# A change to a kernel

A Trainium2 kernel in raw Bass for eight cores. Each change is traced through the code before it is run; then its result is given, and at the end why.

## The inputs

From the reference program:

~~~python
kernel_name = 'mk_recurrent_d1_jaxref_2048_30f04d'
~~~

The reference program's inputs, by name, type and shape, before any split over the cores:

~~~text
L0_attn_x: float32 [8, 2048, 2048]
L0_attn_Wq: float32 [2048, 2048]
L0_attn_Wk: float32 [512, 2048]
L0_attn_Wv: float32 [512, 2048]
L0_attn_Wo: float32 [2048, 2048]
L0_attn_q_norm_w: float32 [128]
L0_attn_k_norm_w: float32 [128]
L0_attn_Wrq: float32 [384, 2048]
L0_attn_Wrk: float32 [384, 2048]
L0_attn_graph_scale: float32 [12]
L0_ffn_gate_w: float32 [5632, 2048]
L0_ffn_up_w: float32 [5632, 2048]
L0_ffn_down_w: float32 [2048, 5632]
L0_ffn_gate_s: float32 [5632]
L0_ffn_up_s: float32 [5632]
L0_ffn_down_s: float32 [2048]
~~~

## The kernel

This version passes the check below. Parts that the changes do not touch are left out, as marked.

~~~python
import numpy as np
import ml_dtypes
from contextlib import ExitStack
import concourse.bass as bass
import concourse.mybir as mybir
from concourse.bass_utils import run_bass_kernel_spmd
F32 = mybir.dt.float32
BF16 = mybir.dt.bfloat16
AF = mybir.ActivationFunctionType
ALU = mybir.AluOpType
AX = mybir.AxisListType
S = 2048
E = 2048
NH = 16
NKV = 4
NGH = 12
INTER = 5632
NIC = INTER // 128
NEC = E // 128
NTT = S // 128
NG = 4
EPS_LN = 1e-5
EPS_RMS = 1e-6
INV_SQRT_D = float(1.0 / np.sqrt(128.0))
BMARGIN2 = 0.012
KB = 1024
NSLOT = 6
PIECE = 2048
P_K, P_Q, P_R, P_F = 0, 4, 20, 26
F_HALF = 2 * INTER // 128
P_F1 = P_F + 90
N_PIECE = P_F1 + F_HALF
NKU = 8
NCF = 1 + 1 + 3 + 12 + 2 * NIC
NQK = NKU + 32
NUNIT = NQK + 12
NPAIR = NQK // 2
NSTEP = NIC
NROW = NIC // 2
PRODUCTS = ("A11", "S1", "S2", "S5", "A22", "S7", "S6")
DOWN = ("M5", "M3", "M7", "M1", "M6", "M2", "M4")
DOWN_A = {"M5": 0, "M7": 1, "M1": 2, "M6": 3, "M2": 4}
DOWN_B = {"M3": 0, "M7": 1, "M1": 2, "M6": 3, "M4": 4}
DOWN_S = {"M3": 0, "M7": 1, "M6": 2, "M4": 3}
NPC = 6
NHP = 11
NSB = 5
NROW_PIECES = NIC // 4
DCOLS = NIC * 512
NGO = 4
NXW = 8
AHEAD = 5
NOS = 8
NVS = 8
VLAG = 3
NQUAD = 16 * (1 + 2 + 3 + 4)
VSUM_G = 2
def _ap(h, off, dims):
    return bass.AP(h, off, dims)
def group_of(p):
    return (1, 0, 2, 3)[p]
def quads_before(p, h):
    return 16 * sum(group_of(pp) + 1 for pp in range(p)) + h * (group_of(p) + 1)
def vector_summed(g, i):
    return g >= VSUM_G and i < g
def vector_quads_before(p, h):
    return sum(16 * group_of(pp) for pp in range(p) if group_of(pp) >= VSUM_G) + (
        h * group_of(p) if group_of(p) >= VSUM_G else 0)
def vector_heads_before(p, h):
    return sum(16 for pp in range(p) if group_of(pp) >= VSUM_G) + (
        h if group_of(p) >= VSUM_G else 0)
def vector_read(k):
    for p in range(NG):
        n = 16 * (group_of(p) + 1)
        if k < n:
            h, i = divmod(k, group_of(p) + 1)
            return vector_quads_before(p, h) + i if vector_summed(group_of(p), i) else None
        k -= n
def fill_range(p, q):
    if p == 0:
        return 0, 0
    n = 16 * (group_of(p) + 1)
    return 64 * q // n, 64 * (q + 1) // n
def fill_tile(p, q):
    a, b = fill_range(p, q)
    return 16 * (p - 1) + b // 4 - 1 if b > a and b % 4 == 0 else None
def chunks(j):
    return 4 if j < NPC - 1 else 2
def last_pair(j):
    return min(2 * j + 1, NHP - 1)
def down_a(d, k, j):
    return NPC * (5 * d + DOWN_A[DOWN[k]]) + j
def down_b(d, k, hp):
    return NHP * (5 * d + DOWN_B[DOWN[k]]) + hp
def down_s(d, k, hp):
    return NHP * (4 * d + DOWN_S[DOWN[k]]) + hp
def b22_slot(d, j):
    return j + 3 * (d % 2)
def b22_loads(d):
    return 2 * (d // 2) + 1 + d % 2
def b11_slot(j):
    return (6, 7, 8, 0, 1, 2)[j]
def b11_loads(d, j):
    return 2 * (d // 2) + (1 if j < 3 else 2)
def output_tile(n):
    d, r = n // 16, n % 16
    s = d % 2
    if r < 4:
        return d // 2, r, s + 2
    if r < 8:
        return d // 2, r, s + 2
    t, own = (r - 8) // 2, (r - 8) % 2
    return d // 2, (t if own else 4 + t), s
def build_program():
    nc = bass.Bass("TRN2", target_bir_lowering=False)
    def dram(name, shape, dt, kind="ExternalInput"):
        return nc.dram_tensor(name, shape, dt, kind=kind)
    x_h = dram("x", [S, E], F32)
    wv_h = dram("wv", [4, 128, PIECE], F32)
    wk_h = dram("wk", [NKV, 128, PIECE], F32)
    wq_h = dram("wq", [NH, 128, PIECE], F32)
    wr_h = dram("wr", [6, 128, PIECE], F32)
    wg_h = dram("wg", [NIC, 128, PIECE], F32)
    wu_h = dram("wu", [NIC, 128, PIECE], F32)
    wd_h = dram("wd", [4, 128, DCOLS], F32)
    wo_h = dram("wo", [16, 128, PIECE], F32)
    cf_h = dram("cf", [128, NCF], F32)
    downs_h = dram("downs_r", [1, E], F32)
    cb_h = dram("cb", [128, 4 * 128], BF16)
    cosf_h = dram("cosf", [128, S], F32)
    sinf_h = dram("sinf", [128, S], F32)
    y_h = dram("y", [S, E], F32, "ExternalOutput")
    spk_h = dram("sp_k", [NKV, 128, S], BF16, "Internal")
    spv_h = dram("sp_v", [128, NTT * 512], BF16, "Internal")
    sprk_h = dram("sp_rk", [3, 128, S], BF16, "Internal")
    sprq_h = dram("sp_rq", [3, 128, S], BF16, "Internal")
    sprqu_h = dram("sp_rqu", [128, S], BF16, "Internal")
    sprks_h = dram("sp_rks", [128, S], BF16, "Internal")
    spq_h = dram("sp_q", [NG, NH, 128, 512], BF16, "Internal")
    spg_h = dram("sp_g", [S, E], BF16, "Internal")
    spo_h = dram("sp_o", [16, 128, PIECE], BF16, "Internal")
    wdb_h = dram("wd_b", [4, 128, DCOLS], BF16, "Internal")
    bst_h = dram("b_st", [4, 6], F32, "Internal")
    xnh_h = dram("sp_xn", [128, NEC * 1024], BF16, "Internal")
    mst_h = dram("m_st", [4, 20], F32, "Internal")
    with ExitStack() as L0:
        sbuf = lambda n, sh, dt: L0.enter_context(nc.sbuf_tensor(n, sh, dt))
        sem = lambda n: L0.enter_context(nc.semaphore(n))
        cb = sbuf("c_b", [128, 4 * 128], BF16)
        ident, onesm, blkm, tri = (cb[:, i * 128:(i + 1) * 128] for i in range(4))
        cf = sbuf("c_f", [128, NCF], F32)
        qnw, knw, gs_cols = cf[:, 0:1], cf[:, 1:2], cf[:, 2:5]
        gates_c, ups_c = cf[:, 17:17 + NIC], cf[:, 17 + NIC:17 + 2 * NIC]
        qnw_eff = sbuf("c_qnweff", [128, 1], F32)
        gs_half = sbuf("c_gshalf", [128, 1], F32)
        gsb = sbuf("c_gsb", [128, 12], F32)
        actcst = sbuf("c_actcst", [128, 8], F32)
        lnst = sbuf("st_ln", [128, 4 * 32], F32)
        maxq2 = sbuf("st_maxq2", [128, 64], F32)
        mst = sbuf("st_m", [128, 20], F32)
        mrb = sbuf("st_mrb", [128, 80], F32)
        kv2 = sbuf("st_kv2", [128, 8], F32)
        kvm = sbuf("st_kvm", [128, 4], F32)
        rst = sbuf("st_r", [128, 12], F32)
        rm = sbuf("st_rm", [128, 6], F32)
        rbc = sbuf("st_rbc", [128, 24], F32)
        rb12 = sbuf("st_rb12", [128, 12], F32)
        bneg = sbuf("st_bneg", [128, 64], F32)
        for i, v in enumerate((EPS_LN, EPS_RMS, 1e-30, BMARGIN2)):
            nc.const_aps.register(F32, v, actcst[:, i:i + 1])
        abase = (nc.sbuf_base + 31) // 32 * 32
        arena = sbuf("arena", [128, 204 * KB // 2], BF16)
        at = lambda n, kb, sh, dt: nc.alloc_sbuf_tensor_at(n, sh, dt, offset=abase + kb * KB)
        xn = at("xn", 0, [128, NEC * S], BF16)
        ring = at("ring", 64, [128, NSLOT * PIECE], BF16)
        hfm2 = at("hfm2", 132, [128, 20 * 1024], BF16)
        sg = at("sg", 88, [128, 2 * 1024], F32)
        downs_b = at("downs_b", 88, [128, 2 * 512], F32)
        xs1 = at("xs1", 104, [128, 3 * 4096], BF16)
        xs2 = at("xs2", 176, [128, 2 * 4096], BF16)
        snap = at("snap", 128, [128, 2 * 512], F32)
        snap1 = at("snap1", 172, [128, 512], F32)
        snap2 = at("snap2", 202, [128, 512], F32)
        w52 = [at("w52_0", 192, [128, 2048], BF16), at("w52_1", 96, [128, 2048], BF16)]
        w67 = [at("w67_0", 196, [128, 2048], BF16), at("w67_1", 100, [128, 2048], BF16)]
        w1 = [at("w1_0", 200, [128, 1024], BF16), at("w1_1", 174, [128, 1024], BF16)]
        aring = at("aring", 64, [128, 3 * 2048], BF16)
        bring = at("bring", 80, [128, 4 * 1024], BF16)
        gout = at("gout", 92, [128, NGO * 512], BF16)
        c11 = at("c11", 96, [128, 4 * 512], F32)
        c22 = [at("c22_0", 128, [128, 2 * 512], F32), at("c22_1", 172, [128, 2 * 512], F32)]
        c12 = at("c12", 184, [128, 2 * 512], F32)
        bres = [at(f"bres{i}", (76, 104, 108, 112, 116, 120, 124, 176, 180)[i], [128, PIECE], BF16)
                for i in range(9)]
        bstr = at("bstr", 192, [128, NSB * 1024], BF16)
        c21 = at("c21", 202, [128, 512], F32)
        xt = at("xt", 88, [128, 4 * E], F32)
# ... lines 198 to 226 left out
        with ExitStack() as PA:
            tp = PA.enter_context(nc.psum_tensor("tp", [128, 2 * E], BF16))
            vps = PA.enter_context(nc.psum_tensor("vps", [128, 2 * 512], F32))
        with ExitStack() as PB:
            ups = PB.enter_context(nc.psum_tensor("u_ps", [128, 2 * 1024], F32))
            sps = PB.enter_context(nc.psum_tensor("u_sum", [128, 1024], F32))
            rps = PB.enter_context(nc.psum_tensor("u_rot", [128, 1024], F32))
        with ExitStack() as PC:
            fps = PC.enter_context(nc.psum_tensor("f_ps", [128, 4096], F32))
        with ExitStack() as PD:
            dps = PD.enter_context(nc.psum_tensor("d_ps", [128, 4096], F32))
        with ExitStack() as PE_:
            sc = PE_.enter_context(nc.psum_tensor("sc", [128, 4 * 512], F32))
            ops = PE_.enter_context(nc.psum_tensor("o_ps", [128, 2 * 512], F32))
            sms = PE_.enter_context(nc.psum_tensor("sm_ps", [128, 512], F32))
            wps = PE_.enter_context(nc.psum_tensor("w_ps", [128, 512], F32))
        with ExitStack() as PF:
            fin = PF.enter_context(nc.psum_tensor("fin", [128, 4096], F32))
# ... lines 245 to 268 left out
        def ring_ap(i, a, n):
            o = (i % NSLOT) * PIECE + a
            return ring[:, o:o + n]
        def piece_loaded(eng, i):
            skipped = 1 if i >= P_F1 and i % NSLOT in (0, 1) else 0
            eng.wait_ge(ringL[i % NSLOT], 16 * (i // NSLOT + 1 - skipped))
        def piece_source(i):
            if i < P_Q:
                return wk_h, i - P_K
            if i < P_R:
                return wq_h, i - P_Q
            if i < P_F:
                return wr_h, i - P_R
            j = i - (P_F if i < P_F1 else P_F1)
            return (wg_h, wu_h)[j // 2 % 2], j // 4 + NROW * (j % 2)
        def piece_used(eng, i):
            if i < P_F:
                eng.wait_ge(uM, 2 * (i + 1))
            else:
                half = 0 if i < P_F1 else 1
                j = i - (P_F1 if half else P_F)
                eng.wait_ge(fP, 7 * (NSTEP * half + j // 2) + 5)
        def o_slot(i):
            return (i % NOS) * PIECE
        def o_loaded(eng, i):
            eng.wait_ge(oL[i % NOS], 16 * (i // NOS + 1))
        def o_used(eng, i):
            ge, hq = i // 4, i % 4
            if ge >= 12 and ge < 15:
                eng.wait_ge((oT if hq == 3 else oW), (4 if hq == 3 else 12) * ge + 4 * (hq % 3) + 4)
            elif hq == 3:
                eng.wait_ge(oT, 4 * (ge + 1))
            else:
                eng.wait_ge(oW, 3 * (4 * ge + 3) + hq + 1)
        def unit(u):
            if u < NKU:
                return "k", u // 2, u % 2
            if u < NQK:
                return "q", (u - NKU) // 2, u % 2
            return "r", (u - NQK) // 2, u % 2
        def value_slot(t):
            o = t % 4 * 512
            return vst[t % NVS // 4][:, o:o + 512]
        def hidden_home(ic):
            if ic < 8:
                return xn, ic * S + 1024, S
            if ic < NROW:
                return xn, 8 * S + (ic - 8) * 1024, 1024
            j = ic - NROW
            if j < 20:
                return hfm2, j * 1024, 1024
            return xn, 8 * S + (j - 20 + 14) * 1024, 1024
        def hidden(ic, a, n):
            t, o, _ = hidden_home(ic)
            return t[:, o + a:o + a + n]
        def hidden_block(t, i, j):
            h, o, stride = hidden_home(NROW * i + 4 * j)
            return _ap(h, o + 512 * t, [[h.shape[1], 128], [stride, chunks(j)], [1, 512]])
        def b11_home(j):
            h, o, stride = hidden_home(NROW + 4 * j)
            return h, o
        def down_tokens(d, k, hp, c, t):
            j, cc = hp // 2, hp % 2 * 2 + c
            if DOWN[k] == "M3":
                return hidden(2 * hp + c, t * 128, 128)
            if DOWN[k] == "M4":
                return hidden(NROW + 2 * hp + c, 512 + t * 128, 128)
            o = down_a(d, k, j) % 3 * 2048 + cc * 512 + t * 128
            return aring[:, o:o + 128]
        def b11_rows(d, hp, n):
            j, cc = hp // 2, hp % 2 * 2
            if d % 2:
                h, o = b11_home(j)
                return _ap(h, o + cc * 1024, [[h.shape[1], 128], [1024, n], [1, 512]])
            return _ap(bres[b11_slot(j)], cc * 512, [[PIECE, 128], [512, n], [1, 512]])
        def b22_rows(d, hp, n):
            return _ap(bres[b22_slot(d, hp // 2)], hp % 2 * 1024, [[PIECE, 128], [512, n], [1, 512]])
        def stream_rows(d, k, hp, n):
            return _ap(bstr, down_s(d, k, hp) % NSB * 1024,
                       [[NSB * 1024, 128], [512, n], [1, 512]])
# ... lines 349 to 360 left out
        def down_bank(d, k, t):
            b = 4 * ((d + k) % 2) + t
            return dps[:, b * 512:(b + 1) * 512]
        def down_pair_used(eng, d, k, hp):
            q = 7 * d + k
            if hp < NHP - 1:
                eng.wait_ge(fD, 10 * q + hp + 1)
            else:
                eng.wait_ge(dT, 4 * (q + 1))
        def b22_loaded(eng, d, j):
            eng.wait_ge(bresL[b22_slot(d, j)], 16 * b22_loads(d))
        def b11_loaded(eng, d, j):
            if d % 2:
                eng.wait_ge(b11L[j], 16 * (d // 2 + 1))
            else:
                eng.wait_ge(bresL[b11_slot(j)], 16 * b11_loads(d, j))
        def stream_loaded(eng, d, k, hp):
            n = down_s(d, k, hp)
            eng.wait_ge(sL[n % NSB], 16 * (n // NSB + 1))
        def c22_tile(t):
            return c22[t // 2][:, t % 2 * 512:(t % 2 + 1) * 512]
        def c11_tile(t):
            return c11[:, t * 512:(t + 1) * 512]
        def keys(kv, j):
            o = (2 * kv + j // 8) * 2048 + j % 8 * 128
            return kvt[:, o:o + 128]
        def values(kv, j):
            o = j // 2 * 2048 + 1024 + j % 2 * 512 + kv * 128
            return kvt[:, o:o + 128]
        def gate_slot(s):
            return gws[s // 4][:, s % 4 * 512:(s % 4 + 1) * 512]
        def step_pieces(n):
            half, m = n // NSTEP, n % NSTEP
            i = (P_F, P_F1)[half] + 2 * m
            return i, i + 1
        def step_set(n):
            return n % 2
        def xsum(i):
            return (xs1, xs1, xs1, xs2, xs2)[i][:, (0, 1, 2, 0, 1)[i] * 4096:
                                                ((0, 1, 2, 0, 1)[i] + 1) * 4096]
# ... lines 401 to 411 left out
        def product_tokens(k, ec):
            name = PRODUCTS[k]
            if name == "S2":
                return xn[:, ec * S:ec * S + 512]
            if name == "S5":
                return xn[:, ec * S + 512:ec * S + 1024]
            i = {"S1": 0, "A11": 1, "A22": 2, "S6": 3, "S7": 4}[name]
            return xsum(i)[:, ec * 512:(ec + 1) * 512]
        def kv_of(h):
            return h // 4
        def load_q(eng, p, half):
            eng.dma_start(
                out=qg[half][:, :],
                in_=_ap(spq_h, (group_of(p) * NH + 8 * half) * 128 * 512,
                        [[512, 128], [128 * 512, 8], [1, 512]]),
            ).then_inc(qL[half], 16)
# ... lines 428 to 443 left out
        with nc.Block("main") as block:
            @block.gpsimd
            def _(gpsimd):
                def load_wv(i):
                    gpsimd.dma_start(
                        out=wvs[:, i * PIECE:(i + 1) * PIECE],
                        in_=_ap(wv_h, i * 128 * PIECE, [[PIECE, 128], [1, PIECE]]),
                    ).then_inc(wvL[i], 16)
                def load_piece(i):
                    src, j = piece_source(i)
                    gpsimd.dma_start(
                        out=ring_ap(i, 0, PIECE),
                        in_=_ap(src, j * 128 * PIECE, [[PIECE, 128], [1, PIECE]]),
                    ).then_inc(ringL[i % NSLOT], 16)
# ... lines 458 to 463 left out
                def cast_down(n):
                    o = n // NROW_PIECES * 128 * DCOLS + n % NROW_PIECES * PIECE
                    gpsimd.dma_start(
                        out=_ap(wdb_h, o, [[DCOLS, 128], [1, PIECE]]),
                        in_=_ap(wd_h, o, [[DCOLS, 128], [1, PIECE]]),
                    ).then_inc(wC, 16)
                def cast_output(n):
                    o = n * 128 * PIECE
                    gpsimd.dma_start(
                        out=_ap(spo_h, o, [[PIECE, 128], [1, PIECE]]),
                        in_=_ap(wo_h, o, [[PIECE, 128], [1, PIECE]]),
                    ).then_inc(oC, 16)
                def down_source(d, i, h, j):
                    o = (d % 2 + 2 * h) * 128 * DCOLS + (NROW * i + 4 * j) * 512
                    return _ap(wdb_h, o, [[DCOLS, 128], [512, chunks(j)], [1, 512]])
# ... lines 479 to 575 left out
            def _(sync):
                def store_v(t):
                    sync.wait_ge(vE, t + 1)
                    sync.dma_start(
                        out=_ap(spv_h, t * 512, [[NTT * 512, 128], [1, 512]]),
                        in_=value_slot(t),
                    ).then_inc(vS[t % NVS], 16)
                def load_x(t):
                    sync.dma_start(
                        out=xt[:, (t % 4) * E:(t % 4 + 1) * E],
                        in_=_ap(x_h, t * 128 * E, [[E, 128], [1, E]]),
                    ).then_inc(xL[t % 4], 16)
# ... lines 588 to 649 left out
                def store_g(n):
                    hh, t, e = output_tile(n)
                    sync.wait_ge(gE, n + 1)
                    sync.dma_start(
                        out=_ap(spg_h, (hh * 8 + t) * 128 * E + e * 512, [[E, 128], [1, 512]]),
                        in_=gout[:, (n % NGO) * 512:(n % NGO + 1) * 512],
                    ).then_inc(gS[n % NGO], 16)
                def load_downs(d):
                    if d % 2 == 0:
                        sync.wait_ge(fH, NIC * (d // 2 + 1))
                    else:
                        sync.wait_ge(dO, 16 * d)
                    sync.dma_start(
                        out=downs_b[:, :],
                        in_=_ap(downs_h, d % 2 * 512, [[0, 128], [1024, 2], [1, 512]])
                    ).then_inc(iD, 16)
                def load_x_quadrant(out, t, e):
                    sync.dma_start(
                        out=out,
                        in_=_ap(xnh_h, 8 * e * 1024 + 512 * t,
                                [[NEC * 1024, 128], [1024, 8], [1, 512]]),
                    ).then_inc(xnL, 16)
# ... lines 672 to 681 left out
                def load_keys():
                    for kv in range(NKV):
                        sync.dma_start(
                            out=_ap(kvt, 2 * kv * 2048, [[8 * 2048, 128], [2048, 2], [1, 1024]]),
                            in_=_ap(spk_h, kv * 128 * S, [[S, 128], [1024, 2], [1, 1024]]),
                        ).then_inc(kL, 16)
# ... lines 688 to 737 left out
                for p in range(NG):
                    n = group_of(p) + 1
                    for q in range(16 * n):
# ... lines 741 to 748 left out
                        i = fill_tile(p, q)
                        if i is not None:
                            store_y(i)
                for i in range(48, 64):
# ... lines 753 to 756 left out
            def _(tensor):
# ... lines 758 to 810 left out
                def norm_relation(v):
                    po = (v % 2) * 1024
                    tensor.wait_ge(uSq, v + 1)
                    tensor.wait_ge(uX, NPAIR + v - NQK)
                    for q in range(2):
                        mm = tensor.matmul(
                            rps[:, q * 512:(q + 1) * 512], blkm,
                            usq[:, po + q * 512:po + (q + 1) * 512], start=True, stop=True)
                    mm.then_inc(uNS, 1)
# ... lines 820 to 921 left out
                    for d in (2 * half, 2 * half + 1):
                        for k in range(7):
                            down_product(d, k)
                def scores(p, h, i, k):
                    kv = kv_of(h)
                    g = group_of(p)
                    cols = [128 * c if i == g else 0 for c in range(4)]
                    outs = []
                    for c in range(4):
                        o0 = c * 512 + (cols[c] if c % 2 == 0 else 0)
                        outs.append(sc[:, o0:o0 + 512 - cols[c]])
                    def banks_free(a):
                        if k == 0:
                            tensor.wait_ge(dV, 60 + 12 + 2 * a + 2)
                        else:
                            tensor.wait_ge(eEx, 2 * (k - 1) + a + 1)
                    def pair_relation(c):
                        a = c % 2
                        kc = h * 1024 + (2 * i + c // 2) * 128
                        tensor.matmul(
                            outs[c], rks[64 * a:64 * a + 64, kc:kc + 128],
                            rqs[p % 2][64 * a:64 * a + 64, h * 512 + cols[c]:(h + 1) * 512],
                            start=True, stop=False)
                    def strip_relation(c):
                        kc = (h - 4) * 512 + i * 128
                        mm = tensor.matmul(
                            outs[c], rkn[32 * c:32 * c + 32, kc:kc + 128],
                            rqn[p % 2][32 * c:32 * c + 32, (h - 4) * 512 + cols[c]:(h - 3) * 512],
                            start=(c >= 2), stop=(c < 2))
                        if c == 1:
                            mm.then_inc(eC, 1)
                    def product(c):
                        j = 4 * i + c
                        strip = 4 <= h < NGH
                        mm = tensor.matmul(
                            outs[c],
                            keys(kv, j),
                            qg[h // 8][:, h % 8 * 512 + cols[c]:(h % 8 + 1) * 512],
                            start=(h >= NGH or (strip and c < 2)), stop=not (strip and c < 2))
                        if c == 3 or (c == 1 and not strip):
                            mm.then_inc(eC, 1)
                    banks_free(0)
                    if h < 4:
                        pair_relation(0)
                        pair_relation(1)
                    product(0)
                    product(1)
                    banks_free(1)
                    if h < 4:
                        pair_relation(2)
                        pair_relation(3)
                    elif h < NGH:
                        for c in range(4):
                            strip_relation(c)
                    product(2)
                    product(3)
                def weighted_values(p, h, i, k):
                    g = group_of(p)
                    x = 16 * p + h
                    kv = kv_of(h)
                    slot = (k % 3) * 2048
                    for c in range(4):
                        if i == 0 and c == 0:
                            if x < 2:
                                tensor.wait_ge(dV, 60 + 16 + x + 1)
                            else:
                                tensor.wait_ge(eNo, x - 1)
                        if c % 2 == 0:
                            if i == g:
                                tensor.wait_ge(eTr, 2 * x + c // 2 + 1)
                            else:
                                tensor.wait_ge(eEx, 2 * k + c // 2 + 1)
                        n0 = 128 * c if i == g else 0
                        off = slot + ((0, 512, 1024, 1280)[c] if i == g else 512 * c)
                        j = 4 * i + c
                        mm = tensor.matmul(
                            ops[:, (x % 2) * 512 + n0:(x % 2 + 1) * 512],
                            values(kv, j),
                            pt[:, off:off + 512 - n0],
                            start=(j == 0), stop=(j == 4 * g + 3))
                    if vector_summed(g, i):
                        mm.then_inc(eQ, 1)
                        return
                    first = i == g if g >= VSUM_G else i == 0
                    if first:
                        if x == 0:
                            tensor.wait_ge(dV, 79)
                        else:
                            tensor.wait_ge(eSc, x)
                    for c in range(4):
                        n0 = 128 * c if i == g else 0
                        off = slot + ((0, 512, 1024, 1280)[c] if i == g else 512 * c)
                        mm = tensor.matmul(
                            sms[:, n0:512], onesm, pt[:, off:off + 512 - n0],
                            start=(first and c == 0),
                            stop=(i == g and c == 3 and g < VSUM_G))
                    mm.then_inc(eQ, 1)
                def vector_sums(p, h):
                    x = 16 * p + h
                    tensor.wait_ge(eHl, vector_heads_before(p, h) + 1)
                    for w in range(2):
                        mm = tensor.matmul(
                            sms[:, :], onesm,
                            hilo[:, (x % 2) * 1024 + w * 512:(x % 2) * 1024 + (w + 1) * 512],
                            start=False, stop=(w == 1))
                    mm.then_inc(eSm, 1)
                def project(p, e, t, hq, out):
                    i = 16 * p + e * 4 + hq
                    if t == 0:
                        o_loaded(tensor, i)
                    if e == 0 and t == 0:
                        tensor.wait_ge(eNo, 16 * p + 4 * hq + 4)
                    for hi in range(4):
                        h = 4 * hq + hi
                        lo = (p % 2) * NH * 512 + h * 512 + t * 128
                        mm = tensor.matmul(
                            out, ob[:, lo:lo + 128],
                            oring[:, o_slot(i) + hi * 512:o_slot(i) + (hi + 1) * 512],
                            start=(h == 0), stop=(h == NH - 1))
                    mm.then_inc(oT if hq == 3 else oW, 1)
                tensor.wait_ge(kL, 16 * 53)
                pending = None
                unsummed = None
                k = 0
                for p in range(NG):
                    n_i = group_of(p) + 1
                    tensor.wait_ge(rL[p % 2], 16 * 12 * (p // 2 + 1))
                    for h in range(NH):
                        if h % 8 == 0:
                            tensor.wait_ge(qL[h // 8], 16 * (p + 1))
                        for i in range(n_i):
                            scores(p, h, i, k)
                            if unsummed is not None:
                                vector_sums(*unsummed)
                                unsummed = None
                            if pending is not None:
                                weighted_values(*pending)
                                if (pending[2] == group_of(pending[0])
                                        and group_of(pending[0]) >= VSUM_G):
                                    unsummed = pending[:2]
                            pending = (p, h, i, k)
                            k += 1
                            for w in range(*fill_range(p, h * n_i + i)):
                                n = 16 * (p - 1) + w // 4
                                if w % 4 == 0:
                                    if n == 0:
                                        tensor.wait_ge(dV, 80)
                                    else:
                                        tensor.wait_ge(oV, n)
                                project(p - 1, w // 16, w // 4 % 4, w % 4, wps[:, :])
                weighted_values(*pending)
                vector_sums(NG - 1, NH - 1)
                for e in range(4):
                    order = [(hq, t) for hq in range(4) for t in range(4)]
                    if e == 3:
                        order = [(hq, t) for t in range(4) for hq in range(4)]
                    for hq, t in order:
                        if hq == 0:
                            if e == 0 and t % 2 == 0:
                                tensor.wait_ge(eEx, 2 * (NQUAD - 1) + t // 2 + 1)
                            elif e == 1 and t < 2:
                                tensor.wait_ge(eNo, 63 + t)
                            elif e == 1:
                                tensor.wait_ge((eSc, oV)[t - 2], (64, 48)[t - 2])
                            elif e >= 2:
                                tensor.wait_ge(oV, 48 + 4 * (e - 2) + t + 1)
                        bank = 4 * (e % 2) + t
                        project(3, e, t, hq, fin[:, bank * 512:(bank + 1) * 512])
            @block.scalar
            def _(scalar):
                scalar.wait_ge(cst, 1)
                def evac_v(t):
                    scalar.wait_ge(vM, t + 1)
                    if t >= NVS:
                        scalar.wait_ge(vS[t % NVS], 16 * (t // NVS))
                    scalar.copy(value_slot(t), vps[:, (t % 2) * 512:(t % 2 + 1) * 512]).then_inc(vE, 1)
                def evac_t(t):
                    scalar.wait_ge(aT, t + 1)
                    scalar.copy(
                        _ap(xn, t * 128, [[NEC * S, 128], [S, NEC], [1, 128]]),
                        _ap(tp, (t % 2) * E, [[2 * E, 128], [128, NEC], [1, 128]]),
                    ).then_inc(aE, 1)
                def inverse_std(t):
                    o = (t % 4) * 32
                    scalar.wait_ge(aS, t + 1)
                    scalar.activation(lnst[:, o + 26:o + 27], lnst[:, o + 25:o + 26], AF.Ln,
                                      bias=EPS_LN)
                    scalar.drain()
                    scalar.activation(lnst[:, o + 27:o + 28], lnst[:, o + 26:o + 27], AF.Exp,
                                      scale=-0.5).then_inc(aR, 1)
                scalar.activation(lnst[:, 126:127], actcst[:, 2:3], AF.Ln)
                inverse_std(0)
                inverse_std(1)
                for t in range(NTT):
                    evac_t(t)
                    if t + 2 < NTT:
                        inverse_std(t + 2)
                    if t >= VLAG:
                        evac_v(t - VLAG)
                for t in range(NTT - VLAG, NTT):
                    evac_v(t)
                for u in range(NUNIT):
                    kind, oc, hh = unit(u)
                    po = (u % 2) * 1024
                    scalar.wait_ge(uM, u + 1)
                    if u >= 2:
                        if u - 2 < NQK:
                            scalar.wait_ge(uSm, u - 1)
                        else:
                            scalar.wait_ge(uNS, NPAIR + u - 1 - NQK)
                    scalar.activation(usq[:, po:po + 1024], ups[:, po:po + 1024],
                                      AF.Square).then_inc(uSq, 1)
                    if kind == "r":
                        continue
                    scalar.wait_ge(uSm, u + 1)
                    scalar.activation(uln[:, :], sps[:, :], AF.Ln, bias=EPS_RMS,
                                      scale=1.0 / 128.0).then_inc(uLn, 1)
                    scalar.drain()
                    if u >= 2:
                        scalar.wait_ge(uH, u - 1)
                    scalar.activation(urs[:, po:po + 1024], uln[:, :], AF.Exp,
                                      scale=-0.5).then_inc(uRs, 1)
                    scalar.wait_ge(uH, u + 1)
                    if u >= 2:
                        scalar.wait_ge(uNS, u // 2)
                    scalar.activation(usq2[:, po:po + 1024], uhat[:, po:po + 1024],
                                      AF.Square).then_inc(uN, 1)
                def bounds():
                    scalar.wait_ge(bD, 1)
                    scalar.activation(maxq2[:, :], maxq2[:, :], AF.Ln, bias=1e-30)
                    scalar.activation(kvm[:, :], kvm[:, :], AF.Ln, bias=1e-30)
                    scalar.wait_ge(bL, 32)
                    scalar.activation(rbc[:, :], rbc[:, :], AF.Ln, bias=1e-30).then_inc(bN, 1)
                    scalar.wait_ge(bP, 1)
                    scalar.activation(maxq2[:, :], maxq2[:, :], AF.Exp, scale=0.5, bias=BMARGIN2)
                    scalar.activation(rb12[:, :], rb12[:, :], AF.Exp, scale=0.5,
                                      bias=BMARGIN2).then_inc(bN, 1)
                def load_values():
                    scalar.wait_ge(dA, down_a(3, 5, NPC - 1) + 1)
                    scalar.dma_start(
                        out=_ap(kvt, 1024, [[8 * 2048, 128], [2048, 8], [1, 1024]]),
                        in_=_ap(spv_h, 0, [[NTT * 512, 128], [1024, 8], [1, 1024]]),
                    ).then_inc(kL, 16)
                    for h in range(4, NGH):
                        for r in range(4):
                            scalar.dma_start(
                                out=rkn[32 * r:32 * r + 32, (h - 4) * 512:(h - 3) * 512],
                                in_=_ap(sprk_h, 32 * h * S + r * 128,
                                        [[S, 32], [512, 4], [1, 128]]),
                            ).then_inc(kL, 16)
                def gate(n, value):
                    scalar.wait_ge(dO, n + 1)
                    if n >= NGO:
                        scalar.wait_ge(gS[n % NGO], 16 * (n // NGO))
                    scalar.activation(gout[:, (n % NGO) * 512:(n % NGO + 1) * 512],
                                      value, AF.Silu).then_inc(gE, 1)
                def last_gates(d):
                    for t in range(4):
                        gate(16 * d + 8 + 2 * t, c22_tile(t))
                        gate(16 * d + 9 + 2 * t, c11_tile(t))
                def down_copies(d, k):
                    if d % 2 and k == 0:
                        scalar.wait_ge(gE, 16 * d)
                    for t in range(4):
                        scalar.wait_ge(dT, 4 * (7 * d + k) + t + 1)
                        scalar.copy((c11_tile, c22_tile)[k](t), down_bank(d, k, t)).then_inc(dC, 1)
                for half in range(2):
                    for m in range(NSTEP):
                        n = NSTEP * half + m
                        row, up = n // 2, n % 2
                        if half == 1 and m == 0:
                            for i in range(NGO):
                                scalar.wait_ge(gS[i], 16 * (32 // NGO))
                        scalar.wait_ge(fP, 7 * n + 1)
                        if n >= 1:
                            scalar.wait_ge(fC, 3 * n - 2)
                        scalar.copy(snap[:, 0:512], fps[:, 2048 * up + 1024:2048 * up + 1536]
                                    ).then_inc(fA, 1)
                        scalar.wait_ge(fP, 7 * n + 2)
                        if n >= 1:
                            scalar.wait_ge(fC, 3 * n - 1)
# ... lines 1203 to 1230 left out
                def log_sum(x):
                    so = (x % 2) * 512
                    p, h = x // 16, x % 16
                    if group_of(p) >= VSUM_G:
                        scalar.wait_ge(eSm, vector_heads_before(p, h) + 1)
                    else:
                        scalar.wait_ge(eQ, quads_before(p, h + 1))
                    if x >= 2:
                        scalar.wait_ge(eNo, x - 1)
                    scalar.activation(rcp[:, so:so + 512], sms[:, :], AF.Ln).then_inc(eSc, 1)
                def inverse_sum(x):
                    so = (x % 2) * 512
                    scalar.drain()
                    scalar.activation(rcp[:, so:so + 512], rcp[:, so:so + 512], AF.Exp,
                                      scale=-1.0).then_inc(eRc, 1)
                scalar.wait_ge(bB, 1)
                k = 0
                last = None
                for p in range(NG):
                    g = group_of(p)
                    for h in range(NH):
                        col = 4 * h + g
                        for i in range(g + 1):
                            for a in range(2):
                                scalar.wait_ge(eC, 2 * k + a + 1)
                                if k >= 3:
                                    scalar.wait_ge(eQ, k - 2)
                                    n = vector_read(k - 3)
                                    if n is not None and a == 0:
                                        scalar.wait_ge(eAc, n + 1)
                                lo, n = 0, 1024
# ... lines 1262 to 1268 left out
                            k += 1
                            if last is not None and i == (1 if g >= VSUM_G else 0):
                                log_sum(last)
                            if last is not None and i == min(1, g):
                                inverse_sum(last)
                        last = 16 * p + h
                log_sum(last)
                inverse_sum(last)
            @block.vector
            def _(vector):
# ... lines 1279 to 1281 left out
                def constants():
                    vector.wait_ge(iL, 16)
                    vector.tensor_scalar(qnw_eff[:, :], qnw, INV_SQRT_D, None, ALU.mult)
                    vector.tensor_scalar(gs_half[:, :], gs_cols[:, 0:1], 0.5, None, ALU.mult)
                    vector.scalar_tensor_tensor(gsb[:, :], cf[:, 5:17], -1.0, cf[:, 5:17],
                                                ALU.mult, ALU.max)
                def stats(t):
                    o = (t % 4) * 32
                    vector.wait_ge(xL[t % 4], 16 * (t // 4 + 1))
                    for c in range(4):
                        vector.bn_stats(
                            lnst[:, o + 6 * c:o + 6 * c + 6],
                            xt[:, (t % 4) * E + c * 512:(t % 4) * E + (c + 1) * 512])
                    vector.drain()
                    vector.bn_aggr(lnst[:, o + 24:o + 26], lnst[:, o:o + 24]).then_inc(aS, 1)
# ... lines 1297 to 1314 left out
                def pair_max(w):
                    vector.wait_ge(uNS, w + 1)
                    col = 16 + w if w < NKV else w - NKV
                    vector.reduce_max(mst[:, col:col + 1], rps[:, 0:512], AX.X).then_inc(uX, 1)
                def relation_max(v):
                    r = v - NQK
                    vector.wait_ge(uNS, NPAIR + r + 1)
                    vector.reduce_max(rst[:, r:r + 1], rps[:, :], AX.X).then_inc(uX, 1)
                def x_part(t, e):
                    return _ap(xn, 8 * e * S + 512 * t, [[NEC * S, 128], [S, 8], [1, 512]])
                def x_sum_out(i):
                    t, o = (xs1, xs1, xs1, xs2, xs2)[i], (0, 1, 2, 0, 1)[i] * 4096
                    return _ap(t, o, [[t.shape[1], 128], [512, 8], [1, 512]])
# ... lines 1328 to 1381 left out
                    def hidden_rows(a):
                        ic = row % NROW + NROW * a
                        vector.wait_ge(fSi, 2 * row + a + 1)
                        vector.drain()
                        vector.scalar_tensor_tensor(
                            hidden(ic, 0, 1024), fps[:, 2048 + 1024 * a:3072 + 1024 * a],
                            ups_c[:, ic:ic + 1], sg[:, a * 1024:(a + 1) * 1024],
                            ALU.mult, ALU.mult).then_inc(fH, 1)
# ... lines 1390 to 1413 left out
                for u in range(NUNIT):
# ... lines 1415 to 1421 left out
                    if kind == "r":
# ... lines 1423 to 1427 left out
                        if oc % 3 == 0:
                            if oc < 3:
                                vector.tensor_copy(rout[:, ro + 1024:ro + 2048], pv)
                            else:
                                vector.tensor_scalar(rout[:, ro + 1024:ro + 2048], pv,
                                                     gs_half[:, 0:1], None, ALU.mult)
                        if oc < 3:
                            gc = gs_half[:, 0:1] if oc == 0 else gs_cols[:, oc:oc + 1]
                            vector.tensor_scalar(rout[:, ro:ro + 1024], pv, gc, None,
                                                 ALU.mult).then_inc(uH, 1)
                        else:
# ... lines 1439 to 1498 left out
                def bounds():
                    vector.wait_ge(bN, 2)
                    vector.tensor_tensor(rb12[:, :], rb12[:, :], gsb[:, :], ALU.mult)
                    vector.tensor_scalar(bneg[:, 48:64], maxq2[:, 48:64], -1.0, None, ALU.mult)
                    vector.drain()
                    vector.scalar_tensor_tensor(
# ... lines 1505 to 1560 left out
                        vector.wait_ge(dC, 8 * d + 4 + t + 1)
                        if t >= 2:
                            vector.wait_ge(gE, 16 * d + t - 1)
                        if t == 0:
                            vector.wait_ge(iD, 16 * (d + 1))
                        vector.tensor_tensor(out, s3, s5, ALU.add)
                        vector.drain()
                        vector.tensor_tensor(out, out, hi, ALU.mult).then_inc(dO, 1)
                        return
                    if k == 0:
                        return
                    vector.wait_ge(dT, 4 * (7 * d + k) + t + 1)
                    vector.drain()
                    if DOWN[k] == "M7":
                        vector.tensor_tensor(s5, bank, s5, ALU.subtract).then_inc(dV, 1)
                    elif DOWN[k] == "M1":
                        vector.tensor_tensor(s5, bank, s5, ALU.add)
                        vector.tensor_tensor(s3, bank, s3, ALU.add).then_inc(dV, 1)
                    elif DOWN[k] == "M6":
                        vector.tensor_tensor(s3, bank, s3, ALU.add).then_inc(dV, 1)
                        vector.tensor_tensor(s5, s5, lo, ALU.mult)
                    elif DOWN[k] == "M2":
                        vector.tensor_tensor(s3, s3, bank, ALU.subtract)
                        vector.drain()
                        vector.tensor_tensor(s3, s3, hi, ALU.mult).then_inc(dO, 1)
                    else:
                        vector.tensor_tensor(c21[:, :], bank, lo, ALU.mult).then_inc(dV, 1)
                        vector.drain()
                        vector.tensor_tensor(s3, c21[:, :], s3, ALU.add).then_inc(dO, 1)
                        vector.tensor_tensor(s5, c21[:, :], s5, ALU.add).then_inc(dO, 1)
                def keep_m2(d, t):
                    vector.wait_ge(gE, 16 * d + 4 + t + 1)
                    vector.tensor_tensor(c22_tile(t), down_bank(d, 5, t), downs_b[:, 0:512],
                                         ALU.mult).then_inc(dV, 1)
                def down_step(d):
                    for k in range(7):
                        for j in range(NPC):
                            if DOWN[k] in DOWN_A and (k > 0 or d % 2 or j >= 2):
                                a_sum(d, k, j)
                            if DOWN[k] in DOWN_B:
                                for hp in range(2 * j, last_pair(j) + 1):
                                    b_sum(d, k, hp)
                            if k == 6 and j >= 3:
                                keep_m2(d, j - 3)
                            if j >= 2 and k > 0:
                                down_combine(d, k - 1, j - 2)
                            elif j >= 2 and d % 2:
                                down_combine(d - 1, 6, j - 2)
                            if d == 0 and k == 1 and j % 2:
                                (bound_maxima, bound_products, bounds)[j // 2]()
                            if k == 6 and j == NPC - 1:
                                keep_m2(d, 3)
                            if d == 1 and k in (5, 6) and j in (1, 3, 5):
                                i = (j + 1) // 2 + (3 if k == 6 else 0) - 1
                                if i < 5:
                                    second_x_sum(i)
                for half in range(2):
                    for m in range(NSTEP):
                        if m + 1 < NSTEP:
                            weight_sums(NSTEP * half + m + 1)
                        else:
                            a_sum(2 * half, 0, 0)
                            a_sum(2 * half, 0, 1)
                        combine(NSTEP * half + m)
                    down_step(2 * half)
                    down_step(2 * half + 1)
                    if half == 0:
                        weight_sums(NSTEP)
                    for t in range(4):
                        down_combine(2 * half + 1, 6, t)
                def add_quad(k, i):
                    po = (k % 3) * 2048
                    if i == 0:
                        vector.wait_ge(eEx, 2 * k + 2)
                        vector.drain()
                        vector.tensor_tensor(acc[:, :], pt[:, po:po + 1024],
                                             pt[:, po + 1024:po + 2048],
                                             ALU.add).then_inc(eAc, 1)
                        return
                    for a in range(2):
                        vector.wait_ge(eEx, 2 * k + a + 1)
                        vector.drain()
                        v = vector.tensor_tensor(
                            acc[:, :], acc[:, :],
                            pt[:, po + a * 1024:po + (a + 1) * 1024], ALU.add)
                    v.then_inc(eAc, 1)
                def split_sum(p, h):
                    x = 16 * p + h
                    n = vector_heads_before(p, h)
                    ho = (x % 2) * 1024
                    vector.drain()
                    vector.tensor_tensor(acc[:, 0:512], acc[:, 0:512], acc[:, 512:1024], ALU.add)
                    if n >= 2:
                        vector.wait_ge(eSm, n - 1)
                    vector.drain()
                    vector.tensor_copy(hilo[:, ho:ho + 512], acc[:, 0:512])
                    vector.drain()
                    vector.tensor_tensor(hilo[:, ho + 512:ho + 1024], acc[:, 0:512],
                                         hilo[:, ho:ho + 512], ALU.subtract).then_inc(eHl, 1)
                def normalise(x):
                    p, h = x // 16, x % 16
                    so = (x % 2) * 512
                    oo = (p % 2) * NH * 512 + h * 512
                    vector.wait_ge(eRc, x + 1)
                    if x == 0:
                        vector.wait_ge(gE, 64)
                    if p >= 2 and h == 0:
                        vector.wait_ge(oT, 16 * (p - 1))
                    vector.tensor_tensor(ob[:, oo:oo + 512], ops[:, so:so + 512],
                                         rcp[:, so:so + 512], ALU.mult).then_inc(eNo, 1)
                def output(i, acc):
                    s = i % NXW
                    vector.wait_ge(oT, i + 1)
                    vector.wait_ge(wL[s], 32 * (i // NXW + 1))
                    vector.tensor_tensor(
                        wtmp[:, (i % 2) * 512:(i % 2 + 1) * 512], acc,
                        gate_slot(s), ALU.mult).then_inc(oV, 1)
                    vector.drain()
                    vector.tensor_tensor(
                        xw[:, s * 512:(s + 1) * 512],
                        wtmp[:, (i % 2) * 512:(i % 2 + 1) * 512],
                        xw[:, s * 512:(s + 1) * 512], ALU.add).then_inc(oY, 1)
                k = 0
                last = None
                for p in range(NG):
                    g = group_of(p)
                    for h in range(NH):
                        for i in range(g + 1):
                            if vector_summed(g, i):
                                add_quad(k, i)
                            if i == g:
                                po = (k % 3) * 2048
                                for a in range(2):
                                    vector.wait_ge(eEx, 2 * k + a + 1)
                                    blocks = _ap(pt, po + 1024 * a,
                                                 [[3 * 2048, 128], [(512, 256)[a], 2], [1, 128]])
                                    vector.tensor_tensor(
                                        blocks, blocks,
                                        _ap(cb, 3 * 128, [[4 * 128, 128], [0, 2], [1, 128]]),
                                        ALU.mult).then_inc(eTr, 1)
                            if last is not None and i == min(g, VSUM_G):
                                normalise(last)
                            n = fill_tile(p, h * (g + 1) + i)
                            if n is not None:
                                output(n, wps[:, :])
                            if i == g and g >= VSUM_G:
                                split_sum(p, h)
                            k += 1
                        last = 16 * p + h
                normalise(last)
                for n in range(48, 64):
                    bank = 4 * (n // 4 % 2) + n % 4
                    output(n, fin[:, bank * 512:(bank + 1) * 512])
    return nc
def r_stores(r):
    n = 0
    for q in range(r % 2, r + 1, 2):
        n += 2 if (q // 2) % 3 == 0 else 1
    return n
def _prep_host(inputs):
    f32 = np.float32
    arr = lambda n: np.asarray(inputs[n], f32)
    g = {}
    strips = lambda WT: np.ascontiguousarray(
        WT.reshape(16, 128, WT.shape[1] // 128, 128).transpose(2, 1, 0, 3)
    ).reshape(WT.shape[1] // 128, 128, PIECE)
    g["wv"] = np.ascontiguousarray(
        arr("L0_attn_Wv").T.reshape(4, 4, 128, 512).transpose(0, 2, 1, 3)).reshape(4, 128, PIECE)
    g["wk"] = strips(arr("L0_attn_Wk").T)
    g["wq"] = strips(arr("L0_attn_Wq").T)
    g["wr"] = np.concatenate([strips(arr("L0_attn_Wrq").T), strips(arr("L0_attn_Wrk").T)])
    g["wg"] = strips(arr("L0_ffn_gate_w").T)
    g["wu"] = strips(arr("L0_ffn_up_w").T)
    blocks = lambda WT: np.ascontiguousarray(
        WT.reshape(-1, 4, 128, 4, 512).transpose(3, 0, 2, 1, 4)).reshape(-1, 128, PIECE)
    g["wd"] = np.ascontiguousarray(
        arr("L0_ffn_down_w").T.reshape(NIC, 128, 4, 512).transpose(2, 1, 0, 3)
    ).reshape(4, 128, DCOLS)
    g["wo"] = blocks(arr("L0_attn_Wo").T)
    gs = arr("L0_attn_graph_scale")
    g["cf"] = np.ascontiguousarray(np.concatenate([
        arr("L0_attn_q_norm_w").reshape(128, 1), arr("L0_attn_k_norm_w").reshape(128, 1),
        np.repeat(gs, 32).reshape(3, 128).T, np.tile(gs.reshape(1, 12), (128, 1)),
        arr("L0_ffn_gate_s").reshape(NIC, 128).T, arr("L0_ffn_up_s").reshape(NIC, 128).T], axis=1))
    g["downs_r"] = np.ascontiguousarray(arr("L0_ffn_down_s").reshape(1, E))
    bf = ml_dtypes.bfloat16
    g["cb"] = np.concatenate([
        np.eye(128), np.ones((128, 128)), np.kron(np.eye(4), np.ones((32, 32))),
        np.triu(np.ones((128, 128)))], axis=1).astype(bf)
    t = np.arange(S, dtype=np.float64)
    invf = 1.0 / (10000.0 ** (np.arange(0, 128, 2, dtype=np.float64) / 128.0))
    fr = np.outer(t, invf)
    emb = np.concatenate([fr, fr], axis=-1)
    g["cosf"] = np.ascontiguousarray(np.cos(emb).T.astype(f32))
    g["sinf"] = np.ascontiguousarray((np.sin(emb) * np.repeat([1.0, -1.0], 64)).T.astype(f32))
    return g
def kernel(**inputs):
    shared = _prep_host(inputs)
    x = np.asarray(inputs["L0_attn_x"], np.float32)
    nc = build_program()
    in_maps = []
    for c in range(8):
        m = dict(shared)
        m["x"] = np.ascontiguousarray(x[c])
        in_maps.append(m)
    res = run_bass_kernel_spmd(nc, in_maps, core_ids=list(range(8)))
    return np.stack([res.results[c]["y"] for c in range(8)], axis=0)
~~~

## The check

Each version is built for the chip and then run in the instruction-level simulator with its race detector on. The run must end, and the outputs must be finite and agree with the reference within bounds. A version can fail by a data race, a semaphore race, a deadlock, NaN or inf, wrong values, a read of memory that it has not written, or a refusal by the build. The simulator fills memory that was never written with NaN and refuses most reads of bytes that still belong to an earlier tile.

## Change 1, to the kernel above

~~~diff
--- before.py
+++ after.py
@@ -54,7 +54,7 @@
 NVS = 8
 VLAG = 3
 NQUAD = 16 * (1 + 2 + 3 + 4)
-VSUM_G = 2
+VSUM_G = 1
 def _ap(h, off, dims):
     return bass.AP(h, off, dims)
 def group_of(p):
@@ -1698,7 +1698,7 @@
                                         blocks, blocks,
                                         _ap(cb, 3 * 128, [[4 * 128, 128], [0, 2], [1, 128]]),
                                         ALU.mult).then_inc(eTr, 1)
-                            if last is not None and i == min(g, VSUM_G):
+                            if last is not None and i == min(g, 2):
                                 normalise(last)
                             n = fill_tile(p, h * (g + 1) + i)
                             if n is not None:
~~~

### Trace

1. The diff, hunk by hunk.
 - Hunk 1: `VSUM_G` goes from 2 to 1. It reaches `vector_summed`, `vector_quads_before`, `vector_heads_before`, `vector_read`, the `sms` flags, `vector_sums`, `log_sum`, `add_quad` and `split_sum`. Buffers: `acc`, `hilo`, PSUM `sms`. Semaphores: eAc, eHl, eSm, eQ, eSc.
 - Hunk 2: `normalise(last)` is now placed by `min(g, 2)` instead of `min(g, VSUM_G)`.

2. Which passes move? `return (1, 0, 2, 3)[p]` gives groups 1, 0, 2, 3 for p = 0..3. With 1 as the threshold, p = 0, 2 and 3 are vector-summed and p = 1 is not. `vector_heads_before(0, h)` = h, for p = 1 it is 16, and for p = 2 it is 16 + h. `vector_quads_before` is h at p = 0, then 16 + 2h at p = 2. Each head of p = 0 gives one eAc, one eHl and one eSm, so the counts match.

3. Hunk 2: for g = 0, 1, 2, 3 the index is 0, 1, 2, 2, exactly the positions under the old constant. Normalisation keeps its places.

4. PSUM `sms` in p = 0. Quad i = 0 returns after the `ops` matmuls with `mm.then_inc(eQ, 1)`. Quad i = 1 is `first`; c = 0 has n0 = 0 and starts over all 512 columns, and c = 1..3 add. `vector_sums` then adds two matmuls with `start=False` and stops at w = 1. The accumulation is well formed.

5. First trips, p = 0. Tensor trip k runs scores(k), then any `unsummed`, then weighted values of k-1. Head 0 is k = 0, 1. Trip 2 does scores(2) and weighted(1), and sets `unsummed` to (0, 0). Trip 3 does scores(3), then `vector_sums(0, 0)`, which waits eHl >= 1. Vector gives that in `split_sum(0, 0)` at its k = 1. Scalar calls `log_sum(0)` at head 1, i = 1, after exp(3), waiting eSm >= 1. Vector calls `normalise(0)` at head 1, i = 1. Does this circle back? scores(3) needs only exp(2), so it does not.

6. A middle trip, head 8: `vector_sums(0, 7)` falls in tensor trip 17, `log_sum(7)` follows exp(17), and `normalise(7)` stands in Vector's step 17 ahead of `split_sum(0, 8)`. weighted(16), in trip 17, waits `eNo, x - 1` = 7, met by `normalise(6)` in step 15. `hilo` reuse at n = 8 waits eSm >= 7. Ordered.

7. The last head of p = 0 crosses into p = 1, where n_i = 1. Head 15 is k = 30, 31. Tensor trip 32 is (p = 1, h = 0, i = 0): scores(32), then weighted(31), then `unsummed = pending[:2]`, that is (0, 15). `vector_sums(0, 15)` can therefore come only in trip 33, after scores(33).

8. What else does trip 32 hold? `for w in range(*fill_range(p, h * n_i + i))`: with p = 1, q = 0 and n = 16 the range is 64*0//16 to 64*1//16, that is 0 to 4. All four w run in this trip, as `project(0, 0, 0, w, ...)`. With e = 0 and t = 0 each meets `tensor.wait_ge(eNo, 16 * p + 4 * hq + 4)`: 4, 8, 12 and 16.

9. Can eNo reach 16 there? eNo rises once per `normalise(x)`, so 16 needs `normalise(15)`. It waits `eRc, x + 1` = 16, given by `inverse_sum(15)` after `log_sum(15)`. With group 1 >= VSUM_G, `log_sum(15)` takes `scalar.wait_ge(eSm, vector_heads_before(p, h) + 1)`, or 16. The sixteenth eSm comes from `vector_sums(0, 15)`, in trip 33 of the same TensorE queue, behind the project of step 8. The cycle closes: TensorE waits on Vector, Vector on Scalar, Scalar on a later TensorE instruction. The Trainium skill's PSUM page says that MATMULs start and complete in program order, and the wait heads the queue, so no schedule escapes.

10. Was the old constant free of this? There `log_sum(15)` waited eQ >= `quads_before(0, 16)` = 32, met by weighted(31), which precedes the fill in trip 32. So the change creates the cycle.

11. The p = 2 to p = 3 crossing: n = 64 gives one w per trip. hq = 3 comes at q = 3, while `vector_sums(2, 15)` comes at q = 1 and `normalise(47)` at Vector's q = 2. No cycle there.

12. Remaining place: `acc` and `hilo` are now written from p = 0. Their homes lie in left-out lines, so an overlap with other data cannot be judged. In printed code, pt reuse is covered by `eAc, n + 1` for `vector_read(k - 3)`.

13. Weighing: the cycle on eNo >= 16 and eSm >= 16 is certain on every schedule. A race through an unseen home of `acc` or `hilo` is only possible. The forecast is a hang at the first projection of pass p = 1.

Verdict before the run: it deadlocks (chance of passing: 3 in 100).

### Result

The version deadlocked.

~~~text
DeadlockException: Deadlock detected!
simulate(): machine quiescent with 5 timeline(s) still parked — deadlock:
  Core 0: PE waits for DVE, DVE waits for ACT, ACT waits for PE.
  Core 0: PE is stuck at I-13889 (EventSemaphore, just before kernel.py:1037): eNo (Sem210) is 15 and must be >= 16. DVE I-25226 (TensorTensor, kernel.py:1669) would add 1, but comes 1 instruction after I-25225, where DVE is stuck; 48 more instructions would add to it.
  Core 0: DVE is stuck at I-25225 (EventSemaphore, just before kernel.py:1669): eRc (Sem209) is 15 and must be >= 16. ACT I-19498 (Activation, kernel.py:1244) would add 1, but comes 4 instructions after I-19494, where ACT is stuck; 48 more instructions would add to it.
  Core 0: ACT is stuck at I-19494 (EventSemaphore, just before kernel.py:1240): eSm (Sem211) is 15 and must be >= 16. PE I-13906 (Matmult, kernel.py:1023) would add 1, but comes 17 instructions after I-13889, where PE is stuck; 32 more instructions would add to it.
  Core 0: PL is stuck at I-1043 (EventSemaphore, just before kernel.py:571): oW (Sem223) is 3 and must be >= 10. PE I-13923 (Matmult, kernel.py:1037) would add 1, but comes 34 instructions after I-13889, where PE is stuck; 188 more instructions would add to it.
  Core 0: SP is stuck at I-1564 (EventSemaphore, just before kernel.py:728): oY (Sem226) is 0 and must be >= 1. DVE I-25231 (TensorTensor, kernel.py:1679) would add 1, but comes 6 instructions after I-25225, where DVE is stuck; 63 more instructions would add to it.
~~~

## Trying a fix

Steps 7 to 9 found it: PE at `eNo` 15 of 16, DVE at `eRc` 15 of 16, ACT at `eSm` 15 of 16. The sixteenth `eSm` must precede the fill, so `vector_sums(0, 15)` moves into trip 32 when `n_i` is 1.

~~~diff
--- before.py
+++ after.py
@@ -1060,4 +1060,7 @@
                                         and group_of(pending[0]) >= VSUM_G):
                                     unsummed = pending[:2]
+                                    if n_i == 1:
+                                        vector_sums(*unsummed)
+                                        unsummed = None
                             pending = (p, h, i, k)
                             k += 1
~~~

`eHl` 16 comes from Vector's step 31, which needs nothing of TensorE's trip 32, so `eSm` reaches 16 ahead of the projection. Each count keeps its total, and `weighted_values` of quad 32 still waits `eSc` 16 before restarting `sms`. The reuse of `hilo` across p = 1 stays ordered. The remaining risk is the left-out homes of `acc` and `hilo`, though the failing run got through fifteen heads without a reported race. Chance of passing: 84 in 100.

The patched version passed the check.

The run confirms that issuing `vector_sums(0, 15)` in trip 32 lets it finish, with no race reported over `acc` and `hilo`; the patched version was not run on a chip. The patch cures the fault and keeps both hunks of the change. At this crossing the sum no longer has `scores(33)` ahead of it on TensorE. The later crossings need no mending.

## Why change 1 failed

The rule comes from the code: a wait must not precede, on its own queue, the instruction that feeds it, directly or through other engines. Before the change the same fill stood in trip 32, but `log_sum(15)` waited for eQ, which weighted values of quad 31 gave ahead of it.

A chip would hang too: the wait is in the TensorE stream ahead of the matmul on which it depends through Scalar and Vector, and the Trainium skill's page on debugging hangs names an unsatisfiable set of semaphore waits as a cause (not run).

The trace in hindsight. The forecast was right, and steps 7 to 9 decided it. Step 13's phrase "at the first projection of pass p = 1" is false. Three projections had been issued and counted (oW is 3); the hang is at the fourth call, hq = 3, as step 8's value 16 implies. Step 10's count of 32 and step 11's q = 1, 2 and 3 hold. Step 12 left the homes of `acc` and `hilo` open; the patched version keeps `VSUM_G = 1` and passed, so the check found no race there.

To carry over. When a threshold moves a pass onto a path whose last result is emitted one trip later, check the first trip of the next pass: whether any wait issued there, such as a projection fill, depends on the deferred instruction behind it on the same queue.
